# A change to a kernel

A Trainium2 kernel in raw Bass. Each change is traced through the code before it is run; then its result is given, and at the end why.

## The inputs

From the reference program:

~~~python
kernel_name = 'mk_lm_tower_d1_tok_ids1024_r4_81226e'
~~~

The reference program's inputs, by name, type and shape:

~~~text
x: int32 [32, 512]
L0_tok_weight: float32 [50257, 256]
L0_tok_keep_mask: float32 [50257, 1]
L0_attn_in_proj_w: float32 [768, 256]
L0_attn_conv_w: float32 [512, 1, 4]
L0_attn_conv_b: float32 [512]
L0_attn_x_proj_w: float32 [128, 512]
L0_attn_dt_proj_w: float32 [512, 512]
L0_attn_dt_proj_b: float32 [512]
L0_attn_A_log: float32 [512, 64]
L0_attn_D: float32 [512]
L0_attn_out_proj_w: float32 [256, 512]
L0_ffn_weight: float32 [256, 256]
L0_ffn_bias: float32 [256]
~~~

## The kernel

This version passes the check below. Parts that the changes do not touch are left out, as marked.

~~~python
from contextlib import ExitStack
import math
import concourse.bass as bass
from concourse import mybir
F32 = mybir.dt.float32
F32R = mybir.dt.float32r
F8 = mybir.dt.float8e4
I32 = mybir.dt.int32
ALU = mybir.AluOpType
ACT = mybir.ActivationFunctionType
AX = mybir.AxisListType
P = 128
LN_EPS = 1e-5
DECAY = 0.9
BLOCK = 32
FP6_MAX = 7.5
SCALE_FLOOR = 1e-30
OUT_SCALE = 0.25 * 0.1
TO_F8 = 2.0 ** -6
NUDGE = 2.0 ** -20
def lm_tower_kernel(nc, x, table, in_wT, conv_w, conv_b, dt_wT, dt_b, out_wT, ffn_w, ffn_b, turned, out):
    NSEQ, _, C = x.shape
    T = C * P
    D = table.shape[1] - 1
    DI = dt_wT.shape[0]
    TAPS = conv_w.shape[2]
    M = DI // P
    KD = D // P
    NB = D // BLOCK
    RING = 4
    assert T == 512 and KD == 2 and M == 4 and C == 4 and TAPS == 4 and NSEQ % RING == 0
    out_rows = out.rearrange("s (c p) d -> s p c d", p=P)
    with ExitStack() as ctx:
        def sb(name, shape, dt=F32):
            return ctx.enter_context(nc.sbuf_tensor(name, shape, dt))
        def psum(name, shape):
            return ctx.enter_context(nc.psum_tensor(name, shape, F32))
        def sem(name):
            return ctx.enter_context(nc.semaphore(name))
# ... lines 40 to 43 left out
        bias = sb("bias", [P, D])
# ... lines 45 to 48 left out
        ident = sb("ident", [P, P])
        decay = sb("decay", [P, T])
        neg_half = sb("neg_half", [P, C])
        ids = sb("ids", [P, 2, C], I32)
        rows = sb("rows", [P, RING, C, D + 1])
        h = rows[:, :, :, 0:D]
        n1 = sb("n1", [P, C, D])
# ... lines 56 to 68 left out
        turned_n = nc.dram_tensor("turned_n", (P, C * D), F32, kind="Internal").ap()
        xT_hi, xT_lo = sb("xT_hi", [P, KD, T], F32R), sb("xT_lo", [P, KD, T], F32R)
        stats1, stats2 = sb("stats1", [P, C, 6]), sb("stats2", [P, C, 6])
        mv1, mv2 = sb("mv1", [P, C, 2]), sb("mv2", [P, C, 2])
        ve1, ve2 = sb("ve1", [P, C]), sb("ve2", [P, C])
        nm1, nm2 = sb("nm1", [P, C]), sb("nm2", [P, C])
        rstd1, rstd2 = sb("rstd1", [P, C]), sb("rstd2", [P, C])
        nmr1, nmr2 = sb("nmr1", [P, C]), sb("nmr2", [P, C])
        amax, bscale, brecip = sb("amax", [P, C * NB]), sb("bscale", [P, C * NB]), sb("brecip", [P, C * NB])
        in_stage = g[:].rearrange("p m t -> p (m t)")[:, 0:KD * (DI + D)].rearrange("p (k o) -> p k o", k=KD)
# ... lines 79 to 87 left out
        Q = P // BLOCK
# ... lines 89 to 101 left out
        zeroed, ident_ready, const_ready = sem("zeroed"), sem("ident_ready"), sem("const_ready")
# ... lines 103 to 105 left out
        gate_b_ready = sem("gate_b_ready")
        ffn_step, ffn_t_psum, ffn_hi_ready, ffn_lo_ready = (
            sem(n) for n in ("ffn_step", "ffn_t_psum", "ffn_hi_ready", "ffn_lo_ready"))
        ids_loaded = [sem(f"ids_loaded{b}") for b in range(2)]
        gathered = [sem(f"gathered{b}") for b in range(RING)]
        stored = [sem(f"stored{b}") for b in range(2)]
        GATHERS = C * 16
        h_ready, bn1_done, aggr1_done, var1_ready, rstd1_ready, nmr1_ready, n1_ready, t1_psum = (
            sem(n) for n in ("h_ready", "bn1_done", "aggr1_done", "var1_ready", "rstd1_ready", "nmr1_ready",
                             "n1_ready", "t1_psum"))
        h_chunk, n1_chunk = sem("h_chunk"), sem("n1_chunk")
        nT_hi_ready, nT_lo_ready = sem("nT_hi_ready"), sem("nT_lo_ready")
        u_psum = [sem(f"u_psum{m}") for m in range(M)]
        tap3_done = [sem(f"tap3_done{m}") for m in range(M)]
        tap2_done = [sem(f"tap2_done{m}") for m in range(M)]
# ... lines 121 to 130 left out
        scan_ready = [sem(f"scan_ready{d}") for d in range(KD)]
        m_psum = [sem(f"m_psum{b}") for b in range(2)]
        h2_ready = [sem(f"h2_ready{b}") for b in range(2)]
        bn2_done, aggr2_done, var2_ready, rstd2_ready, nmr2_ready, n2_ready = (
            sem(n) for n in ("bn2_done", "aggr2_done", "var2_ready", "rstd2_ready", "nmr2_ready", "n2_ready"))
        amax_ready, bscale_ready, brecip_ready, q_ready, xd_ready, t2_psum = (
            sem(n) for n in ("amax_ready", "bscale_ready", "brecip_ready", "q_ready", "xd_ready", "t2_psum"))
        xb_ready = sem("xb_ready")
        turned_written, xT_loaded = sem("turned_written"), sem("xT_loaded")
        n_turned, n_written, nT_loaded = (sem(n) for n in ("n_turned", "n_written", "nT_loaded"))
        xT_hi_ready, xT_lo_ready = sem("xT_hi_ready"), sem("xT_lo_ready")
        bias_added, f_psum, result_ready = sem("bias_added"), sem("f_psum"), sem("result_ready")
        def f32(ap):
            return ap.bitcast(F32)
        def flat(ap):
            return ap.rearrange("p k t -> p (k t)")
        def by_token(xT_part):
            return flat(xT_part).rearrange("p (m a i) -> p m a i", a=Q, i=BLOCK)
        def later(v):
            return not isinstance(v, int) or v > 0
        class Step:
            def __init__(self, s, r, turn):
# ... lines 153 to 157 left out
                self.tail = not known or 0 <= s - 2 < NSEQ
                self.front = not known or s + 1 < NSEQ
                self.early = not known or s + 2 < NSEQ
                self.gather = not known or 0 <= s and s + 2 < NSEQ
                self.load = not known or 0 <= s and s + 3 < NSEQ
                self.first = known and s == 0
                self.second = known and s == 1
                self.by_block = not known or s - 1 < NSEQ - 2
                self.back_parts = (0, 1) if known and s - 1 == NSEQ - 1 else (None,)
                self.tail_parts = (0, 1) if known and s - 2 == NSEQ - 1 else (None,)
            def ring(self, k):
                return (self.r + k) % RING, self.turn + (self.r + k) // RING + 1
            def pair(self, k):
                return 2 * self.turn + (self.r + k) // 2 + 1
        def span(part):
            return slice(0, C) if part is None else slice(part * C // 2, (part + 1) * C // 2)
        def token_span(part):
            return slice(span(part).start * P, span(part).stop * P)
        def block_span(part):
            return slice(span(part).start * NB, span(part).stop * NB)
        def linear_psum(st):
            return psZ_chunks if st.back and not st.main else psO
        def turned_by_pe(s, part):
            return s - (NSEQ - 2) + 1 + (part or 0)
# ... lines 182 to 185 left out
        lead_in = Step(-1, -1 % RING, -1)
# ... lines 187 to 198 left out
        def _(sp):
            sp.dma_start(ids[:, 0, :], x[0]).then_inc(ids_loaded[0], 16)
            sp.dma_start(in_stage, in_wT.rearrange("(k p) o -> p k o", p=P)).then_inc(in_loaded, 16)
            sp.dma_start(ids[:, 1, :], x[1]).then_inc(ids_loaded[1], 16)
            sp.dma_start(fw, ffn_w.rearrange("(t p) k -> p t k", p=P)).then_inc(ffn_loaded, 16)
            sp.wait_ge(gathered[0], GATHERS)
            sp.dma_start(dt_stage[:], dt_wT.rearrange("(k p) o -> p k o", p=P)).then_inc(dt_loaded, 16)
            sp.dma_start(ow_stage[:], out_wT.rearrange("(k p) o -> p k o", p=P)).then_inc(ow_loaded, 16)
            sp.dma_start(cw[:], conv_w).then_inc(small_loaded, 16)
            sp.dma_start(cb[:], conv_b).then_inc(small_loaded, 16)
            sp.dma_start(dtb[:], dt_b).then_inc(small_loaded, 16)
            sp.dma_start(bias[:], ffn_b.partition_broadcast(P)).then_inc(bias_loaded, 16)
            sp.dma_start(ids[:, 0, :], x[2]).then_inc(ids_loaded[0], 16)
            def step(st):
                s = st.s
                if st.tail and st.main:
                    sp.wait_ge(xb_ready, s - 1)
                    sp.dma_start(turned, xb[:]).then_inc(turned_written, 16)
                    sp.wait_ge(turned_written, 16 * (s - 1))
                    for q in range(Q):
                        blocks = turned.rearrange("(a j) (q n) -> q j a n", a=Q, q=Q)[q]
                        sp.dma_start(xT[q * BLOCK:(q + 1) * BLOCK, :].rearrange("j (a n) -> j a n", a=Q),
                                     blocks).then_inc(xT_loaded, 16)
                if st.front:
                    sp.wait_ge(nT_lo_ready, s + 1)
                    sp.wait_ge(n_turned, s + 1)
                    sp.dma_start(turned_n, nb_blocks[:]).then_inc(n_written, 16)
                    sp.wait_ge(n_written, 16 * (s + 1))
                    for q in range(Q):
                        blocks = turned_n.rearrange("(a j) (q n) -> q j a n", a=Q, q=Q)[q]
                        sp.dma_start(nT[q * BLOCK:(q + 1) * BLOCK, :].rearrange("j (a n) -> j a n", a=Q),
                                     blocks).then_inc(nT_loaded, 16)
                if st.load:
                    ring, turn = st.ring(1)
                    sp.wait_ge(gathered[ring], GATHERS * turn)
                    sp.dma_start(ids[:, st.nb, :], x[s + 3]).then_inc(ids_loaded[st.nb], 16)
                if st.tail:
                    for part in st.tail_parts:
                        sp.wait_ge(result_ready, s - 1 + (part or 0))
                        sp.dma_start(out_rows[s - 2][:, span(part)],
                                     h2[:, st.b, span(part)]).then_inc(stored[st.b], 16)
            steps(sp, step)
            sp.wait_ge(stored[0], 16 * (NSEQ // 2))
            sp.wait_ge(stored[1], 16 * (NSEQ // 2 + 1))
        @block.gpsimd
        def _(pool):
            pool.memset(ident[:], 0.0).then_inc(zeroed, 1)
            pool.memset(decay[:], DECAY).then_inc(const_ready, 1)
            pool.memset(neg_half[:], -0.5).then_inc(const_ready, 1)
            pool.wait_ge(zeroed, 1)
            pool.affine_select(out=ident[:], in_=ident[:], compare_op=ALU.not_equal, fill=1.0, base=0,
                               pattern=[[-1, P]], channel_multiplier=1).then_inc(ident_ready, 1)
            def gather(b, ring, chunks):
                for c in chunks:
                    at = bass.IndirectOffsetOnAxis(ap=ids[:, b, c:c + 1], axis=0)
                    pool.indirect_dma_start(out=rows[:, ring, c, :], out_offset=None, in_=table,
                                            in_offset=at).then_inc(gathered[ring], 16)
            for n in range(2):
                pool.wait_ge(ids_loaded[n], 16)
                gather(n, n, range(C))
            pool.wait_ge(const_ready, 2)
            def step(st):
                s = st.s
                def split_g(m, s):
                    pool.wait_ge(g_hi_ready[m], s + 1)
                    if m == 0 and later(s):
                        pool.wait_ge(o_psum[1], s)
                    pool.tensor_tensor(g_lo[:, m, :], g[:, m, :], f32(g_hi[:, m, :]),
                                       ALU.subtract).then_inc(g_lo_ready[m], 1)
                def split_u(m):
                    pool.wait_ge(u_hi_ready[m], s + 1)
                    if m == 0 and later(s):
                        pool.wait_ge(z_psum[M - 1], s)
                    pool.tensor_tensor(u_lo[:, m, :], u[:, m, :], f32(u_hi[:, m, :]),
                                       ALU.subtract).then_inc(u_lo_ready[m], 1)
                def inverse_root1():
                    pool.wait_ge(var1_ready, s + 2)
                    if later(s + 1):
                        pool.wait_ge(n1_ready, s + 1)
                    pool.tensor_tensor(rstd1[:], ve1[:], neg_half[:], ALU.pow).then_inc(rstd1_ready, 1)
                    pool.wait_ge(rstd1_ready, s + 2)
                    pool.tensor_tensor(nmr1[:], nm1[:], rstd1[:], ALU.mult).then_inc(nmr1_ready, 1)
                def inverse_root2(part):
                    cs = span(part)
                    pool.wait_ge(var2_ready, s + (part or 0))
                    if later(s - 1):
                        pool.wait_ge(n2_ready, s - 1)
                    pool.tensor_tensor(rstd2[:, cs], ve2[:, cs], neg_half[:, cs],
                                       ALU.pow).then_inc(rstd2_ready, 1)
                    pool.wait_ge(rstd2_ready, s + (part or 0))
                    pool.tensor_tensor(nmr2[:, cs], nm2[:, cs], rstd2[:, cs], ALU.mult).then_inc(nmr2_ready, 1)
                def add_bias():
                    for part in st.tail_parts:
                        pool.wait_ge(n2_ready, s - 1 + (part or 0))
                        cs = h2[:, st.b, span(part)]
                        pool.tensor_tensor(cs, cs, bias[:].unsqueeze(1).to_broadcast([P, cs.shape[1], D]),
                                           ALU.add).then_inc(bias_added, 1)
                def split_xT():
                    pool.wait_ge(xT_hi_ready, s - 1)
                    pool.tensor_tensor(by_token(xT_lo[:]), xT_by_token, f32(by_token(xT_hi[:])),
                                       ALU.subtract).then_inc(xT_lo_ready, 1)
# ... lines 300 to 304 left out
                        for part in st.back_parts:
                            inverse_root2(part)
                    return
                if st.gather:
                    pool.wait_ge(ids_loaded[st.b], 16 * st.pair(2))
                    if later(s - 1):
                        pool.wait_ge(h2_ready[1], s - 1)
                if st.front:
                    inverse_root1()
                if st.back:
                    split_g(M - 1, s - 1)
                if st.gather:
                    gather(st.b, st.ring(2)[0], (0, 1))
                if st.main:
                    split_u(0)
                    split_u(1)
                if st.gather:
                    gather(st.b, st.ring(2)[0], (2, 3))
                if st.tail:
                    add_bias()
                if st.main:
                    split_u(2)
                    split_u(3)
                if st.tail:
                    split_xT()
                if st.back:
                    inverse_root2(None)
                if st.main:
                    split_g(0, s)
                    split_g(1, s)
                    split_g(2, s)
            step(lead_in)
            pool.wait_ge(dt_hi_ready, 1)
            pool.tensor_tensor(dt_lo[:], dt_stage[:], f32(dt_hi[:]), ALU.subtract).then_inc(dt_lo_ready, 1)
# ... lines 339 to 341 left out
        def _(act):
# ... lines 343 to 353 left out
            def step(st):
                s, nb = st.s, st.nb
                def first_tap(m):
                    act.wait_ge(u_psum[m], s + 1)
                    if later(s):
                        act.wait_ge(gated[m], s)
                    act.activation(u[:, m, :], u_psum_tile(st, m), ACT.Identity, bias=cb[:, m:m + 1],
                                   scale=cw[:, m, TAPS - 1:TAPS]).then_inc(tap3_done[m], 1)
                def split_u(m):
                    act.wait_ge(u_ready[m], s + 1)
                    if m == 0 and later(s):
                        act.wait_ge(z_psum[M - 1], s)
                    act.activation(u_hi[:, m, :], u[:, m, :], ACT.Copy).then_inc(u_hi_ready[m], 1)
                def tanh(m):
                    act.wait_ge(z_psum[m], s + 1)
                    act.activation(psZ[:, m % 2, :], psZ[:, m % 2, :], ACT.Tanh, bias=gate_b[:, m:m + 1],
                                   scale=0.5).then_inc(tanh_ready[m], 1)
                def split_g(m, s=s):
                    act.wait_ge(gated[m], s + 1)
                    if m == 0 and later(s):
                        act.wait_ge(o_psum[1], s)
                    act.activation(g_hi[:, m, :], g[:, m, :], ACT.Copy).then_inc(g_hi_ready[m], 1)
                def mask_rows(ahead):
                    ring, turn = st.ring(ahead)
                    act.wait_ge(gathered[ring], GATHERS * turn)
                    for c in range(C):
                        ins = act.activation(h[:, ring, c, :], h[:, ring, c, :], ACT.Copy,
                                             scale=rows[:, ring, c, D:D + 1])
                        if ahead == 1 and c < C - 1:
                            ins.then_inc(h_chunk, 1)
                    ins.then_inc(h_ready, 1)
                def normalise1():
                    ring = st.ring(1)[0]
                    act.wait_ge(nmr1_ready, s + 2)
                    if st.first:
                        act.wait_ge(t1_psum, 1)
                    elif st is not lead_in:
                        act.wait_ge(n_turned, s)
                    for c in range(C):
                        to, h_c = n1[:, c, :], h[:, ring, c, :]
                        if st is not lead_in:
                            to, h_c = n1_blocks[:, :, :, c, :], h_c.rearrange("p (k q j) -> p k q j", k=KD, q=Q)
                        ins = act.activation(to, h_c, ACT.Identity, bias=nmr1[:, c:c + 1],
                                             scale=rstd1[:, c:c + 1])
                        if st is lead_in and c < C - 1:
                            ins.then_inc(n1_chunk, 1)
                    ins.then_inc(n1_ready, 1)
                def normalise2(part):
                    act.wait_ge(nmr2_ready, s + (part or 0))
                    if later(s - 1):
                        act.wait_ge(q_ready, s - 1)
                    for c in range(C)[span(part)]:
                        if st.by_block:
                            to = n2_blocks[:, :, :, c, :]
                            h2_c = h2[:, nb, c, :].rearrange("p (k q j) -> p k q j", k=KD, q=Q)
                        else:
                            to, h2_c = n2[:, c, :], h2[:, nb, c, :]
                        ins = act.activation(to, h2_c, ACT.Identity, bias=nmr2[:, c:c + 1],
                                             scale=rstd2[:, c:c + 1])
                    ins.then_inc(n2_ready, 1)
                def split_xT():
                    if st.main:
                        act.wait_ge(xT_loaded, Q * 16 * (s - 1))
                        act.activation(by_token(xT_hi[:]), xT_by_token, ACT.Copy).then_inc(xT_hi_ready, 1)
                        return
                    for part in st.tail_parts:
                        act.wait_ge(t2_psum, turned_by_pe(s - 2, part))
                        t = token_span(part)
                        act.activation(xT_hi[:, :, t], xd_psum(part)[:, :, t], ACT.Copy).then_inc(xT_hi_ready, 1)
                def split_nT():
                    if st is lead_in:
                        act.wait_ge(t1_psum, 1)
                        act.activation(nT_hi[:, nb], psT[:], ACT.Copy).then_inc(nT_hi_ready, 1)
                        return
                    act.wait_ge(nT_loaded, Q * 16 * (s + 1))
                    if later(s):
                        act.wait_ge(m_psum[1], s)
                    act.activation(by_token(nT_hi[:, nb]), nT_by_token, ACT.Copy).then_inc(nT_hi_ready, 1)
                if st is lead_in:
                    mask_rows(1)
                    normalise1()
                    split_nT()
                    mask_rows(2)
                    return
                if not st.main:
                    if st.back:
# ... lines 440 to 451 left out
                if st.first:
                    first_tap(2)
                    first_tap(3)
                if st.front:
                    normalise1()
                split_u(0)
                split_u(1)
                if not st.first:
                    first_tap(2)
                    first_tap(3)
                split_u(2)
                if st.tail:
                    split_xT()
                split_u(3)
                if st.early:
                    mask_rows(2)
                if st.front:
                    split_nT()
                tanh(0)
                tanh(1)
                if st.back:
                    normalise2(None)
# ... lines 474 to 486 left out
        def _(dve):
            def blocks(ap):
                return ap.rearrange("p c (b k) -> p (c b) k", k=BLOCK)
            def spread(ap):
                return ap.unsqueeze(2).to_broadcast([P, ap.shape[1], BLOCK])
# ... lines 492 to 524 left out
            def choose_weight():
                dve.wait_ge(ffn_step, 11)
                dve.tensor_tensor(fd, fd, fabove, ALU.mult).then_inc(ffn_step, 1)
                dve.wait_ge(ffn_step, 12)
                dve.tensor_tensor(fq_low, fq_low, fd, ALU.add).then_inc(ffn_step, 1)
                dve.wait_ge(ffn_step, 13)
                dve.scalar_tensor_tensor(blocks(fw), blocks(fq_low), 1.0 / TO_F8, spread(bscale[:, 0:nw]),
                                         ALU.mult, ALU.mult).then_inc(ffn_step, 1)
# ... lines 533 to 535 left out
            def step(st):
                s, nb = st.s, st.nb
                taps_done = [0] * M
                def convolve(*order):
                    done = (tap3_done, tap2_done, tap1_done, u_ready)
                    for m in order:
                        taps_done[m] += 1
                        back = taps_done[m]
                        dve.wait_ge(done[back - 1][m], s + 1)
                        dve.scalar_tensor_tensor(u[:, m, back:T], u_psum_tile(st, m)[:, 0:T - back],
                                                 cw[:, m, TAPS - 1 - back:TAPS - back], u[:, m, back:T],
                                                 ALU.mult, ALU.add).then_inc(done[back][m], 1)
# ... lines 548 to 554 left out
                def statistics2(half):
                    dve.wait_ge(h2_ready[half], s)
                    for c in range(C)[span(half)]:
                        ins = dve.bn_stats(stats2[:, c, :], h2[:, nb, c, :])
                    if half == 1 or st.back_parts[0] is not None:
                        ins.then_inc(bn2_done, 1)
                def variance2(part):
                    dve.wait_ge(const_ready, 2)
                    dve.wait_ge(bn2_done, s + (part or 0))
                    for c in range(C)[span(part)]:
                        ins = dve.bn_aggr(mv2[:, c, :], stats2[:, c, :])
                    ins.then_inc(aggr2_done, 1)
                    dve.wait_ge(aggr2_done, s + (part or 0))
                    dve.tensor_scalar(nm2[:, span(part)], mv2[:, span(part), 0], -1.0, None, ALU.mult)
                    dve.tensor_scalar(ve2[:, span(part)], mv2[:, span(part), 1], LN_EPS, None,
                                      ALU.add).then_inc(var2_ready, 1)
                def block_max(part):
                    dve.wait_ge(n2_ready, s + (part or 0))
                    dve.tensor_reduce(amax[:, block_span(part)], blocks(n2[:, span(part)]), AX.X, ALU.max,
                                      apply_absolute_value=True).then_inc(amax_ready, 1)
                def block_scale(part):
                    bs = block_span(part)
                    dve.wait_ge(amax_ready, s + (part or 0))
                    dve.tensor_scalar(bscale[:, bs], amax[:, bs], 1.0 / FP6_MAX, SCALE_FLOOR, ALU.mult,
                                      ALU.max).then_inc(bscale_ready, 1)
                def inverse_scale(part):
                    bs = block_span(part)
                    if not st.main:
                        dve.wait_ge(t2_psum, turned_by_pe(s - 2, None))
                    dve.wait_ge(bscale_ready, s + (part or 0))
                    dve.reciprocal(brecip[:, bs], bscale[:, bs]).then_inc(brecip_ready, 1)
                def round_to_grid(part):
                    bs = block_span(part)
                    dve.wait_ge(const_ready, 2)
                    dve.wait_ge(brecip_ready, s + (part or 0))
                    dve.scalar_tensor_tensor(q8[:, bs], blocks(n2[:, span(part)]), TO_F8, spread(brecip[:, bs]),
                                             ALU.mult, ALU.mult, saturate=False).then_inc(q_ready, 1)
                def dequantise(part, own=True):
                    bs = block_span(part)
                    dve.wait_ge(const_ready, 2)
                    if own:
                        dve.wait_ge(q_ready, s + (part or 0))
                    dve.scalar_tensor_tensor(blocks(xd[:, span(part)]), q8[:, bs], 1.0 / TO_F8,
                                             spread(bscale[:, bs]), ALU.mult, ALU.mult).then_inc(xd_ready, 1)
                def split_xT(part, s=s):
                    t = token_span(part)
                    dve.wait_ge(xT_hi_ready, s - 1 + (part or 0))
                    dve.tensor_tensor(xT_lo[:, :, t], xd_psum(part)[:, :, t], f32(xT_hi[:, :, t]),
                                      ALU.subtract).then_inc(xT_lo_ready, 1)
                def add_linear(part):
                    cs = span(part)
                    dve.wait_ge(bias_added, s - 1 + (part or 0))
                    dve.wait_ge(f_psum, s - 1 + (part or 0))
                    dve.tensor_tensor(h2[:, st.b, cs], h2[:, st.b, cs], linear_psum(st)[:, cs, :],
                                      ALU.add).then_inc(result_ready, 1)
                def gate(m, s=s):
                    dve.wait_ge(tanh_ready[m], s + 1)
                    if later(s):
                        dve.wait_ge(g_lo_ready[m], s)
                    dve.scalar_tensor_tensor(g[:, m, :], psZ[:, m % 2, :], 3.0, u[:, m, :], ALU.add,
                                             ALU.mult).then_inc(gated[m], 1)
                def scan(d):
                    dve.wait_ge(o_psum[d], s)
                    if later(s - 1):
                        dve.wait_ge(m_psum[1], s - 1)
                    dve.tensor_tensor_scan(scanned[:, d, :], decay[:], psY[:, d, :], 0.0, ALU.mult,
                                           ALU.add).then_inc(scan_ready[d], 1)
# ... lines 622 to 647 left out
                        add_linear(0)
                        add_linear(1)
                    return
                def statistics1(ahead):
                    for c in range(C):
                        if ahead == 1 and c < C - 1:
                            dve.wait_ge(h_chunk, c + 1)
                        elif c in (0, C - 1):
                            dve.wait_ge(h_ready, s + ahead + 1)
                        ins = dve.bn_stats(stats1[:, c, :], h[:, st.ring(ahead)[0], c, :])
                    ins.then_inc(bn1_done, 1)
                def variance1(ahead):
                    dve.wait_ge(const_ready, 2)
                    dve.wait_ge(bn1_done, s + ahead + 1)
                    for c in range(C):
                        ins = dve.bn_aggr(mv1[:, c, :], stats1[:, c, :])
                    ins.then_inc(aggr1_done, 1)
                    dve.wait_ge(aggr1_done, s + ahead + 1)
                    if later(s + ahead):
                        dve.wait_ge(nmr1_ready, s + ahead)
                    dve.tensor_scalar(nm1[:], mv1[:, :, 0], -1.0, None, ALU.mult)
                    dve.tensor_scalar(ve1[:], mv1[:, :, 1], LN_EPS, None, ALU.add).then_inc(var1_ready, 1)
                def quantise():
                    block_scale(None)
                    inverse_scale(None)
                    round_to_grid(None)
                def turn_blocks():
                    dve.wait_ge(xd_ready, s - 1)
                    if later(s - 2):
                        dve.wait_ge(turned_written, 16 * (s - 2))
                    dve.transpose(xb[:], flat(xd[:])).then_inc(xb_ready, 1)
                def turn_n1():
                    dve.wait_ge(n1_ready, s + 2)
                    if later(s):
                        dve.wait_ge(n_written, 16 * s)
                    dve.transpose(nb_blocks[:], flat(n1[:])).then_inc(n_turned, 1)
                def split_nT():
                    dve.wait_ge(nT_hi_ready, s + 2)
                    if st is not lead_in:
                        dve.tensor_tensor(by_token(nT_lo[:, nb]), nT_by_token, f32(by_token(nT_hi[:, nb])),
                                          ALU.subtract).then_inc(nT_lo_ready, 1)
                        return
                    dve.tensor_tensor(nT_lo[:, nb], psT[:], f32(nT_hi[:, nb]), ALU.subtract).then_inc(nT_lo_ready, 1)
                if st is lead_in:
                    statistics1(1)
                    variance1(1)
                    weight_neighbours()
                    split_nT()
                    statistics1(2)
                    variance1(2)
                    return
                if st.tail:
                    dequantise(None, own=False)
                    turn_blocks()
                if st.back:
                    gate(M - 1, s - 1)
                convolve(0, 1, 0, 1, 0, 1)
                if st.front:
                    turn_n1()
                if st.back:
                    scan(0)
                    scan(1)
# ... lines 710 to 716 left out
                    statistics2(1)
                    variance2(None)
                if st.early:
                    statistics1(2)
                    variance1(2)
                gate(0)
                gate(1)
                if st.first:
                    choose_weight()
                if st.tail:
                    add_linear(None)
                if st.front:
                    split_nT()
                if st.back:
                    block_max(None)
                    quantise()
# ... lines 733 to 912 left out
def kernel(**inputs):
# ... lines 914 to 917 left out
    ids = np.asarray(inputs["x"])
# ... lines 919 to 935 left out
    for name, a in laid.items():
        a = np.ascontiguousarray(a)
        arrays[name] = a
        args.append(nc.dram_tensor(name, a.shape, mybir.dt.from_np(a.dtype), kind="ExternalInput").ap())
    d_model = laid["ffn_w"].shape[0]
    args.append(nc.dram_tensor("turned", (P, 4 * d_model), F32, kind="Internal").ap())
    args.append(nc.dram_tensor("out", (n_seq, n_tok, d_model), F32, kind="ExternalOutput").ap())
# ... lines 943 to 946 left out
~~~

## The check

Each version is built for the chip and then run in the instruction-level simulator with its race detector on. The run must end, and the outputs must be finite and agree with the reference within bounds. A version can fail by a data race, a semaphore race, a deadlock, NaN or inf, wrong values, a read of memory that it has not written, or a refusal by the build. The simulator fills memory that was never written with NaN and refuses most reads of bytes that still belong to an earlier tile.

## Change 1, to the kernel above

~~~diff
--- before.py
+++ after.py
@@ -15,6 +15,7 @@
 BLOCK = 32
 FP6_MAX = 7.5
 SCALE_FLOOR = 1e-30
+ROOT_SCALE = 1.0 / 16.0
 OUT_SCALE = 0.25 * 0.1
 TO_F8 = 2.0 ** -6
 NUDGE = 2.0 ** -20
@@ -28,7 +29,7 @@
     KD = D // P
     NB = D // BLOCK
     RING = 4
-    assert T == 512 and KD == 2 and M == 4 and C == 4 and TAPS == 4 and NSEQ % RING == 0
+    assert D * ROOT_SCALE ** 2 == 1.0 and T == 512 and KD == 2 and M == 4 and C == 4 and TAPS == 4 and NSEQ % RING == 0
     out_rows = out.rearrange("s (c p) d -> s p c d", p=P)
     with ExitStack() as ctx:
         def sb(name, shape, dt=F32):
@@ -49,7 +50,7 @@
         ident = sb("ident", [P, P])
         decay = sb("decay", [P, T])
         neg_half = sb("neg_half", [P, C])
-        ids = sb("ids", [P, 2, C], I32)
+        ids = sb("ids", [P, RING, C], I32)
         rows = sb("rows", [P, RING, C, D + 1])
         h = rows[:, :, :, 0:D]
         n1 = sb("n1", [P, C, D])
@@ -72,6 +73,9 @@
         mv1, mv2 = sb("mv1", [P, C, 2]), sb("mv2", [P, C, 2])
         ve1, ve2 = sb("ve1", [P, C]), sb("ve2", [P, C])
         nm1, nm2 = sb("nm1", [P, C]), sb("nm2", [P, C])
+        sum1, square1 = sb("sum1", [P, C]), sb("square1", [P, C])
+        minus_1, minus_mean, eps = sb("minus_1", [P, C]), sb("minus_mean", [P, C]), sb("eps", [P, C])
+        minus_mean_part, nm1_part = sb("minus_mean_part", [P, C]), sb("nm1_part", [P, C])
         rstd1, rstd2 = sb("rstd1", [P, C]), sb("rstd2", [P, C])
         nmr1, nmr2 = sb("nmr1", [P, C]), sb("nmr2", [P, C])
         amax, bscale, brecip = sb("amax", [P, C * NB]), sb("bscale", [P, C * NB]), sb("brecip", [P, C * NB])
@@ -106,7 +110,7 @@
         gate_b_ready = sem("gate_b_ready")
         ffn_step, ffn_t_psum, ffn_hi_ready, ffn_lo_ready = (
             sem(n) for n in ("ffn_step", "ffn_t_psum", "ffn_hi_ready", "ffn_lo_ready"))
-        ids_loaded = [sem(f"ids_loaded{b}") for b in range(2)]
+        ids_loaded = [sem(f"ids_loaded{b}") for b in range(RING)]
         gathered = [sem(f"gathered{b}") for b in range(RING)]
         stored = [sem(f"stored{b}") for b in range(2)]
         GATHERS = C * 16
@@ -114,6 +118,7 @@
             sem(n) for n in ("h_ready", "bn1_done", "aggr1_done", "var1_ready", "rstd1_ready", "nmr1_ready",
                              "n1_ready", "t1_psum"))
         h_chunk, n1_chunk = sem("h_chunk"), sem("n1_chunk")
+        mean1_ready, square1_ready = sem("mean1_ready"), sem("square1_ready")
         nT_hi_ready, nT_lo_ready = sem("nT_hi_ready"), sem("nT_lo_ready")
         u_psum = [sem(f"u_psum{m}") for m in range(M)]
         tap3_done = [sem(f"tap3_done{m}") for m in range(M)]
@@ -131,8 +136,8 @@
         scan_ready = [sem(f"scan_ready{d}") for d in range(KD)]
         m_psum = [sem(f"m_psum{b}") for b in range(2)]
         h2_ready = [sem(f"h2_ready{b}") for b in range(2)]
-        bn2_done, aggr2_done, var2_ready, rstd2_ready, nmr2_ready, n2_ready = (
-            sem(n) for n in ("bn2_done", "aggr2_done", "var2_ready", "rstd2_ready", "nmr2_ready", "n2_ready"))
+        bn2_done, aggr2_done, mean2_ready, var2_ready, rstd2_ready, nmr2_ready, n2_ready = (
+            sem(n) for n in ("bn2_done", "aggr2_done", "mean2_ready", "var2_ready", "rstd2_ready", "nmr2_ready", "n2_ready"))
         amax_ready, bscale_ready, brecip_ready, q_ready, xd_ready, t2_psum = (
             sem(n) for n in ("amax_ready", "bscale_ready", "brecip_ready", "q_ready", "xd_ready", "t2_psum"))
         xb_ready = sem("xb_ready")
@@ -158,9 +163,10 @@
                 self.tail = not known or 0 <= s - 2 < NSEQ
                 self.front = not known or s + 1 < NSEQ
                 self.early = not known or s + 2 < NSEQ
-                self.gather = not known or 0 <= s and s + 2 < NSEQ
-                self.load = not known or 0 <= s and s + 3 < NSEQ
+                self.gather = not known or s + 3 < NSEQ
+                self.load = not known or 0 <= s and s + 4 < NSEQ
                 self.first = known and s == 0
+                self.turn_ahead = (1, 2) if self.first else (2,) if self.early else ()
                 self.second = known and s == 1
                 self.by_block = not known or s - 1 < NSEQ - 2
                 self.back_parts = (0, 1) if known and s - 1 == NSEQ - 1 else (None,)
@@ -200,6 +206,7 @@
             sp.dma_start(ids[:, 0, :], x[0]).then_inc(ids_loaded[0], 16)
             sp.dma_start(in_stage, in_wT.rearrange("(k p) o -> p k o", p=P)).then_inc(in_loaded, 16)
             sp.dma_start(ids[:, 1, :], x[1]).then_inc(ids_loaded[1], 16)
+            sp.dma_start(ids[:, 2, :], x[2]).then_inc(ids_loaded[2], 16)
             sp.dma_start(fw, ffn_w.rearrange("(t p) k -> p t k", p=P)).then_inc(ffn_loaded, 16)
             sp.wait_ge(gathered[0], GATHERS)
             sp.dma_start(dt_stage[:], dt_wT.rearrange("(k p) o -> p k o", p=P)).then_inc(dt_loaded, 16)
@@ -208,7 +215,7 @@
             sp.dma_start(cb[:], conv_b).then_inc(small_loaded, 16)
             sp.dma_start(dtb[:], dt_b).then_inc(small_loaded, 16)
             sp.dma_start(bias[:], ffn_b.partition_broadcast(P)).then_inc(bias_loaded, 16)
-            sp.dma_start(ids[:, 0, :], x[2]).then_inc(ids_loaded[0], 16)
+            sp.dma_start(ids[:, 3, :], x[3]).then_inc(ids_loaded[3], 16)
             def step(st):
                 s = st.s
                 if st.tail and st.main:
@@ -219,19 +226,19 @@
                         blocks = turned.rearrange("(a j) (q n) -> q j a n", a=Q, q=Q)[q]
                         sp.dma_start(xT[q * BLOCK:(q + 1) * BLOCK, :].rearrange("j (a n) -> j a n", a=Q),
                                      blocks).then_inc(xT_loaded, 16)
-                if st.front:
-                    sp.wait_ge(nT_lo_ready, s + 1)
-                    sp.wait_ge(n_turned, s + 1)
+                for ahead in st.turn_ahead:
+                    sp.wait_ge(n_turned, s + ahead)
+                    sp.wait_ge(nT_lo_ready, s + ahead)
                     sp.dma_start(turned_n, nb_blocks[:]).then_inc(n_written, 16)
-                    sp.wait_ge(n_written, 16 * (s + 1))
+                    sp.wait_ge(n_written, 16 * (s + ahead))
                     for q in range(Q):
                         blocks = turned_n.rearrange("(a j) (q n) -> q j a n", a=Q, q=Q)[q]
                         sp.dma_start(nT[q * BLOCK:(q + 1) * BLOCK, :].rearrange("j (a n) -> j a n", a=Q),
                                      blocks).then_inc(nT_loaded, 16)
                 if st.load:
-                    ring, turn = st.ring(1)
+                    ring, turn = st.ring(0)
                     sp.wait_ge(gathered[ring], GATHERS * turn)
-                    sp.dma_start(ids[:, st.nb, :], x[s + 3]).then_inc(ids_loaded[st.nb], 16)
+                    sp.dma_start(ids[:, ring, :], x[s + 4]).then_inc(ids_loaded[ring], 16)
                 if st.tail:
                     for part in st.tail_parts:
                         sp.wait_ge(result_ready, s - 1 + (part or 0))
@@ -245,6 +252,10 @@
             pool.memset(ident[:], 0.0).then_inc(zeroed, 1)
             pool.memset(decay[:], DECAY).then_inc(const_ready, 1)
             pool.memset(neg_half[:], -0.5).then_inc(const_ready, 1)
+            pool.memset(minus_1[:], -1.0).then_inc(const_ready, 1)
+            pool.memset(minus_mean[:], -1.0 / D).then_inc(const_ready, 1)
+            pool.memset(minus_mean_part[:], -ROOT_SCALE / D).then_inc(const_ready, 1)
+            pool.memset(eps[:], LN_EPS).then_inc(const_ready, 1)
             pool.wait_ge(zeroed, 1)
             pool.affine_select(out=ident[:], in_=ident[:], compare_op=ALU.not_equal, fill=1.0, base=0,
                                pattern=[[-1, P]], channel_multiplier=1).then_inc(ident_ready, 1)
@@ -256,7 +267,7 @@
             for n in range(2):
                 pool.wait_ge(ids_loaded[n], 16)
                 gather(n, n, range(C))
-            pool.wait_ge(const_ready, 2)
+            pool.wait_ge(const_ready, 6)
             def step(st):
                 s = st.s
                 def split_g(m, s):
@@ -271,21 +282,31 @@
                         pool.wait_ge(z_psum[M - 1], s)
                     pool.tensor_tensor(u_lo[:, m, :], u[:, m, :], f32(u_hi[:, m, :]),
                                        ALU.subtract).then_inc(u_lo_ready[m], 1)
-                def inverse_root1():
-                    pool.wait_ge(var1_ready, s + 2)
-                    if later(s + 1):
-                        pool.wait_ge(n1_ready, s + 1)
+                def inverse_root1(ahead):
+                    pool.wait_ge(var1_ready, s + ahead + 1)
                     pool.tensor_tensor(rstd1[:], ve1[:], neg_half[:], ALU.pow).then_inc(rstd1_ready, 1)
-                    pool.wait_ge(rstd1_ready, s + 2)
+                    pool.wait_ge(rstd1_ready, s + ahead + 1)
                     pool.tensor_tensor(nmr1[:], nm1[:], rstd1[:], ALU.mult).then_inc(nmr1_ready, 1)
+                def mean1(ahead):
+                    pool.wait_ge(h_ready, s + ahead + 1)
+                    pool.tensor_tensor(nm1[:], sum1[:], minus_mean[:], ALU.mult)
+                    pool.tensor_tensor(nm1_part[:], sum1[:], minus_mean_part[:],
+                                       ALU.mult).then_inc(mean1_ready, 1)
+                def variance1(ahead):
+                    pool.wait_ge(square1_ready, s + ahead)
+                    pool.tensor_tensor(ve1[:], square1[:], eps[:], ALU.add).then_inc(var1_ready, 1)
                 def inverse_root2(part):
-                    cs = span(part)
-                    pool.wait_ge(var2_ready, s + (part or 0))
+                    cs, count = span(part), s + (part or 0)
+                    pool.wait_ge(aggr2_done, count)
                     if later(s - 1):
                         pool.wait_ge(n2_ready, s - 1)
+                    pool.tensor_tensor(nm2[:, cs], mv2[:, cs, 0], minus_1[:, cs], ALU.mult).then_inc(mean2_ready, 1)
+                    pool.tensor_tensor(ve2[:, cs], mv2[:, cs, 1], eps[:, cs], ALU.add).then_inc(var2_ready, 1)
+                    pool.wait_ge(var2_ready, count)
                     pool.tensor_tensor(rstd2[:, cs], ve2[:, cs], neg_half[:, cs],
                                        ALU.pow).then_inc(rstd2_ready, 1)
-                    pool.wait_ge(rstd2_ready, s + (part or 0))
+                    pool.wait_ge(mean2_ready, count)
+                    pool.wait_ge(rstd2_ready, count)
                     pool.tensor_tensor(nmr2[:, cs], nm2[:, cs], rstd2[:, cs], ALU.mult).then_inc(nmr2_ready, 1)
                 def add_bias():
                     for part in st.tail_parts:
@@ -305,34 +326,43 @@
                         for part in st.back_parts:
                             inverse_root2(part)
                     return
-                if st.gather:
-                    pool.wait_ge(ids_loaded[st.b], 16 * st.pair(2))
-                    if later(s - 1):
-                        pool.wait_ge(h2_ready[1], s - 1)
-                if st.front:
-                    inverse_root1()
+                def gather_ahead():
+                    ring, turn = st.ring(3)
+                    gather(ring, ring, range(C))
+                if st is lead_in:
+                    inverse_root1(1)
+                    pool.wait_ge(ids_loaded[2], 16)
+                    gather_ahead()
+                    mean1(2)
+                    return
+                if st.tail:
+                    add_bias()
                 if st.back:
                     split_g(M - 1, s - 1)
-                if st.gather:
-                    gather(st.b, st.ring(2)[0], (0, 1))
-                if st.main:
-                    split_u(0)
-                    split_u(1)
-                if st.gather:
-                    gather(st.b, st.ring(2)[0], (2, 3))
-                if st.tail:
-                    add_bias()
-                if st.main:
-                    split_u(2)
-                    split_u(3)
+                if st.first:
+                    variance1(1)
+                    inverse_root1(1)
+                if st.early:
+                    mean1(2)
+                split_u(0)
+                split_u(1)
+                if st.early:
+                    variance1(2)
+                    inverse_root1(2)
+                split_u(2)
+                split_u(3)
                 if st.tail:
                     split_xT()
+                if st.gather:
+                    ring, turn = st.ring(3)
+                    pool.wait_ge(ids_loaded[ring], 16 * turn)
                 if st.back:
                     inverse_root2(None)
-                if st.main:
-                    split_g(0, s)
-                    split_g(1, s)
-                    split_g(2, s)
+                if st.gather:
+                    gather_ahead()
+                split_g(0, s)
+                split_g(1, s)
+                split_g(2, s)
             step(lead_in)
             pool.wait_ge(dt_hi_ready, 1)
             pool.tensor_tensor(dt_lo[:], dt_stage[:], f32(dt_hi[:]), ALU.subtract).then_inc(dt_lo_ready, 1)
@@ -378,17 +408,26 @@
                     act.wait_ge(gathered[ring], GATHERS * turn)
                     for c in range(C):
                         ins = act.activation(h[:, ring, c, :], h[:, ring, c, :], ACT.Copy,
-                                             scale=rows[:, ring, c, D:D + 1])
+                                             scale=rows[:, ring, c, D:D + 1], accum_out=sum1[:, c:c + 1])
                         if ahead == 1 and c < C - 1:
                             ins.then_inc(h_chunk, 1)
                     ins.then_inc(h_ready, 1)
-                def normalise1():
-                    ring = st.ring(1)[0]
-                    act.wait_ge(nmr1_ready, s + 2)
-                    if st.first:
+                def n1_free(ahead):
+                    if st.first and ahead == 1:
                         act.wait_ge(t1_psum, 1)
-                    elif st is not lead_in:
-                        act.wait_ge(n_turned, s)
+                    else:
+                        act.wait_ge(n_turned, s + ahead - 1)
+                def square1_rows(ahead):
+                    ring = st.ring(ahead)[0]
+                    act.wait_ge(mean1_ready, s + ahead)
+                    n1_free(ahead)
+                    for c in range(C):
+                        ins = act.activation(n1[:, c, :], h[:, ring, c, :], ACT.Square, bias=nm1_part[:, c:c + 1],
+                                             scale=ROOT_SCALE, accum_out=square1[:, c:c + 1])
+                    ins.then_inc(square1_ready, 1)
+                def normalise1(ahead):
+                    ring = st.ring(ahead)[0]
+                    act.wait_ge(nmr1_ready, s + ahead + 1)
                     for c in range(C):
                         to, h_c = n1[:, c, :], h[:, ring, c, :]
                         if st is not lead_in:
@@ -431,9 +470,9 @@
                     act.activation(by_token(nT_hi[:, nb]), nT_by_token, ACT.Copy).then_inc(nT_hi_ready, 1)
                 if st is lead_in:
                     mask_rows(1)
-                    normalise1()
+                    normalise1(1)
+                    mask_rows(2)
                     split_nT()
-                    mask_rows(2)
                     return
                 if not st.main:
                     if st.back:
@@ -452,22 +491,26 @@
                 if st.first:
                     first_tap(2)
                     first_tap(3)
-                if st.front:
-                    normalise1()
+                    square1_rows(1)
                 split_u(0)
                 split_u(1)
+                if st.first:
+                    normalise1(1)
+                if st.early:
+                    mask_rows(2)
+                    square1_rows(2)
                 if not st.first:
                     first_tap(2)
                     first_tap(3)
-                split_u(2)
                 if st.tail:
                     split_xT()
+                split_u(2)
                 split_u(3)
                 if st.early:
-                    mask_rows(2)
+                    normalise1(2)
+                tanh(0)
                 if st.front:
                     split_nT()
-                tanh(0)
                 tanh(1)
                 if st.back:
                     normalise2(None)
@@ -559,15 +602,11 @@
                     if half == 1 or st.back_parts[0] is not None:
                         ins.then_inc(bn2_done, 1)
                 def variance2(part):
-                    dve.wait_ge(const_ready, 2)
+                    dve.wait_ge(const_ready, 6)
                     dve.wait_ge(bn2_done, s + (part or 0))
                     for c in range(C)[span(part)]:
                         ins = dve.bn_aggr(mv2[:, c, :], stats2[:, c, :])
                     ins.then_inc(aggr2_done, 1)
-                    dve.wait_ge(aggr2_done, s + (part or 0))
-                    dve.tensor_scalar(nm2[:, span(part)], mv2[:, span(part), 0], -1.0, None, ALU.mult)
-                    dve.tensor_scalar(ve2[:, span(part)], mv2[:, span(part), 1], LN_EPS, None,
-                                      ALU.add).then_inc(var2_ready, 1)
                 def block_max(part):
                     dve.wait_ge(n2_ready, s + (part or 0))
                     dve.tensor_reduce(amax[:, block_span(part)], blocks(n2[:, span(part)]), AX.X, ALU.max,
@@ -585,13 +624,13 @@
                     dve.reciprocal(brecip[:, bs], bscale[:, bs]).then_inc(brecip_ready, 1)
                 def round_to_grid(part):
                     bs = block_span(part)
-                    dve.wait_ge(const_ready, 2)
+                    dve.wait_ge(const_ready, 6)
                     dve.wait_ge(brecip_ready, s + (part or 0))
                     dve.scalar_tensor_tensor(q8[:, bs], blocks(n2[:, span(part)]), TO_F8, spread(brecip[:, bs]),
                                              ALU.mult, ALU.mult, saturate=False).then_inc(q_ready, 1)
                 def dequantise(part, own=True):
                     bs = block_span(part)
-                    dve.wait_ge(const_ready, 2)
+                    dve.wait_ge(const_ready, 6)
                     if own:
                         dve.wait_ge(q_ready, s + (part or 0))
                     dve.scalar_tensor_tensor(blocks(xd[:, span(part)]), q8[:, bs], 1.0 / TO_F8,
@@ -648,23 +687,21 @@
                         add_linear(0)
                         add_linear(1)
                     return
-                def statistics1(ahead):
+                def statistics1():
                     for c in range(C):
-                        if ahead == 1 and c < C - 1:
+                        if c < C - 1:
                             dve.wait_ge(h_chunk, c + 1)
-                        elif c in (0, C - 1):
-                            dve.wait_ge(h_ready, s + ahead + 1)
-                        ins = dve.bn_stats(stats1[:, c, :], h[:, st.ring(ahead)[0], c, :])
+                        else:
+                            dve.wait_ge(h_ready, 1)
+                        ins = dve.bn_stats(stats1[:, c, :], h[:, st.ring(1)[0], c, :])
                     ins.then_inc(bn1_done, 1)
-                def variance1(ahead):
-                    dve.wait_ge(const_ready, 2)
-                    dve.wait_ge(bn1_done, s + ahead + 1)
+                def variance1():
+                    dve.wait_ge(const_ready, 6)
+                    dve.wait_ge(bn1_done, 1)
                     for c in range(C):
                         ins = dve.bn_aggr(mv1[:, c, :], stats1[:, c, :])
                     ins.then_inc(aggr1_done, 1)
-                    dve.wait_ge(aggr1_done, s + ahead + 1)
-                    if later(s + ahead):
-                        dve.wait_ge(nmr1_ready, s + ahead)
+                    dve.wait_ge(aggr1_done, 1)
                     dve.tensor_scalar(nm1[:], mv1[:, :, 0], -1.0, None, ALU.mult)
                     dve.tensor_scalar(ve1[:], mv1[:, :, 1], LN_EPS, None, ALU.add).then_inc(var1_ready, 1)
                 def quantise():
@@ -676,10 +713,10 @@
                     if later(s - 2):
                         dve.wait_ge(turned_written, 16 * (s - 2))
                     dve.transpose(xb[:], flat(xd[:])).then_inc(xb_ready, 1)
-                def turn_n1():
-                    dve.wait_ge(n1_ready, s + 2)
-                    if later(s):
-                        dve.wait_ge(n_written, 16 * s)
+                def turn_n1(ahead):
+                    dve.wait_ge(n1_ready, s + ahead + 1)
+                    if not (st.first and ahead == 1):
+                        dve.wait_ge(n_written, 16 * (s + ahead - 1))
                     dve.transpose(nb_blocks[:], flat(n1[:])).then_inc(n_turned, 1)
                 def split_nT():
                     dve.wait_ge(nT_hi_ready, s + 2)
@@ -689,12 +726,10 @@
                         return
                     dve.tensor_tensor(nT_lo[:, nb], psT[:], f32(nT_hi[:, nb]), ALU.subtract).then_inc(nT_lo_ready, 1)
                 if st is lead_in:
-                    statistics1(1)
-                    variance1(1)
+                    statistics1()
+                    variance1()
                     weight_neighbours()
                     split_nT()
-                    statistics1(2)
-                    variance1(2)
                     return
                 if st.tail:
                     dequantise(None, own=False)
@@ -702,8 +737,8 @@
                 if st.back:
                     gate(M - 1, s - 1)
                 convolve(0, 1, 0, 1, 0, 1)
-                if st.front:
-                    turn_n1()
+                if st.first:
+                    turn_n1(1)
                 if st.back:
                     scan(0)
                     scan(1)
@@ -717,16 +752,15 @@
                     statistics2(1)
                     variance2(None)
                 if st.early:
-                    statistics1(2)
-                    variance1(2)
+                    turn_n1(2)
                 gate(0)
+                if st.front:
+                    split_nT()
                 gate(1)
                 if st.first:
                     choose_weight()
                 if st.tail:
                     add_linear(None)
-                if st.front:
-                    split_nT()
                 if st.back:
                     block_max(None)
                     quantise()
~~~

### Trace

1. Hunks in order.
- `ROOT_SCALE` and the assert: D = 256 is required.
- `ids` grows to RING slots. New [P, C] buffers: `sum1`, `square1`, three constants plus `eps`, and `nm1_part`.
- `ids_loaded` becomes four semaphores. `mean1_ready`, `square1_ready` and `mean2_ready` are new.
- `Step`: `gather` needs s+3, `load` needs s+4, and `turn_ahead` is new.
- SP: id loads are in ring slots; `turned_n`/`nT` traffic runs one item earlier.
- Pool: four more memsets; `mean1`, `variance1`, and the nm2/ve2 arithmetic; gathers move to item s+3.
- ACT: accumulator outputs, `square1_rows`, and `normalise1(2)`, reordered with the taps and `split_xT`.
- DVE: the steady statistics1/variance1 go, `turn_n1(2)` comes in, and `split_nT` moves after gate(0).

2. Constants. The increments on `const_ready` are decay, neg_half, minus_1, minus_mean, minus_mean_part and eps, six in all. `pool.wait_ge(const_ready, 6)` precedes `step(lead_in)`, so every constant is written before use. 256 · (1/16)² = 1, so the assert holds. Growth is about 150 bytes per partition.

3. Ids and gathers. SP loads x[0..3] into slots 0..3. The lead-in has r = 3, turn = -1; ring(3) gives slot 2 and turn 1, and Pool waits `ids_loaded[2]` at 16. Step 0 uses slot 3 at 16. Step 1 uses slot 0, turn 2, so 32; SP step 0 loaded x[4] there after `gathered[0]` reached 64. Step 5 uses slot 0, turn 3, 48, loaded by SP step 4. The last gather is at s = NSEQ-4 and the last load at s = NSEQ-5. The bounds of a run-time loop are in `steps`, which is left out. With NSEQ a multiple of 4 and the old x[s+3] in range, a four-step loop starting at 4 ends at NSEQ-5, so x[s+4] fits; nothing printed contradicts that.

4. Does the gather of item s+3 overwrite rows still being read? The slot holds item s-1, and the old `h2_ready` wait is gone. But `gather_ahead()` now follows `inverse_root2(None)`, with `pool.wait_ge(aggr2_done, count)`, count = s. DVE fires that after `statistics2` waited `h2_ready[half]` at s for both halves. At s = 1, item 4 enters slot 0 only after item 0 was added. For s = -1 and 0 the slots are fresh. The wait `aggr2_done` replaces the removed one, and is even one item stronger, as required.

5. Counts of the first norm.
- `h_ready`: 1 and 2 in the lead-in, then s+3 in step s.
- `mean1_ready`: lead-in 1, step s gives s+2. `square1_rows(1)` in step 0 waits 1; `square1_rows(2)` waits s+2.
- `square1_ready`: step 0 gives 1 and 2, step s gives s+2; `variance1(ahead)` waits s+ahead.
- `var1_ready`: DVE 1, Pool 2 and 3 in step 0, then s+3. `inverse_root1` waits s+ahead+1.
- `nmr1_ready` and `n1_ready` follow the same counts.
All agree.

6. Reuse of `sum1`. The lead-in masks item 0, then item 1. Between the two, `normalise1(1)` waits `nmr1_ready` 1, which derives from `h_ready` 1. Item 1's sum is read by Pool before `mean1_ready` 1, and ACT takes that wait in `square1_rows(1)` before step 0's `mask_rows(2)`. In step 5, `mask_rows(2)` follows step 4's wait on `mean1_ready` 6.

7. Reuse of `nm1_part`, `square1`, `nm1`, `rstd1` and `nmr1`. `mean1(2)` waits h_ready s+3, which ACT issues after its earlier squares. ACT rewrites `square1` after the next `mean1_ready`, which Pool issues after `variance1`. `inverse_root1` lost its `n1_ready` wait; `square1_ready` is issued by ACT after the previous `normalise1`, and ScalarE's queue is strict FIFO by the Trainium skill's PSUM page. `nm1` passes Pool to Pool on the same partitions, and `wait_ge(rstd1_ready...)` is on a later Pool instruction, so the GPSIMD page's warning about cores reading other cores' partitions is not touched.

8. Values and legality. (h/16 - sum/(16·256))² summed gives the variance; eps is added, then pow -0.5. `Square` takes a [P,1] bias, and the accumulator output is a feature of ACTIVATE in fp32. Pool touches only SBUF: `mv2`, `sum1`, `square1`.

9. `n1` as scratch. `n1_free(1)` in step 0 waits `t1_psum` 1; otherwise `n_turned` ≥ s+ahead-1. `n_turned` is 1, 2 in step 0 and s+2 in step s, so step 0 ahead 2 needs 1 and step 1 needs 2. `normalise1` overwrites the squares only after nmr1, which depends on square1_ready.

10. Turn path. `turn_n1(2)` waits `n_written` 16(s+1): step 0 gets 16 from ahead = 1, step 5 gets 96 from SP step 4. SP's write for item s+2 waits `nT_lo_ready` s+2, meaning items up to s+1 are split, so both `turned_n` and `nT` are free. ACT waits `nT_loaded` 64(s+1), and the next load cannot start before DVE's split of that item. Last: step NSEQ-3 turns item NSEQ-1, and step NSEQ-2 splits it.

11. Deadlock, step 0. ACT squares item 1, splits u0 and u1, and waits nmr1 2 from Pool, which needs only square1. DVE has convolved 0 and 1, then turns item 1, and SP loads it. ACT masks item 2; Pool means, splits u0/u1, does variance and root; ACT splits u2/u3, normalises; DVE turns item 2. Then tanh(0), gate(0), ACT split_nT, DVE split_nT, tanh(1), gate(1). SP's second turn needs `nT_lo_ready` 2, produced there. DVE's convolution of 2 and 3 is in left-out lines; the old order tanh(0) after split_u(3) requires it before gate(0), and those lines precede the printed `statistics2(1)`.

12. Middle step. ACT taps 2 and 3 after `square1_rows(2)`, whose mean1 comes after Pool's `split_g(M-1)` and `add_bias`; these need n2_ready s-1 and the previous item's gate, both earlier. SP's store follows its turn wait, which does not need that store. No cycle appears.

13. Is `xT_hi` free with `split_xT` before split_u(2)? `xT_loaded` at s-1 follows `xb_ready` s-1, which DVE issues after step s-1's `add_linear` waited `f_psum`. Closed.

14. `mv2` is now read by Pool. DVE rewrites it next step, after `block_max` waited `n2_ready` s, downstream of nmr2. In the halves case, counts s and s+1 touch different columns. `nm2` has `mean2_ready`; `ve2` has `var2_ready`. The non-main code is partly left out, but the printed counts fit.

15. DVE no longer waits `h_ready` for later items before its residual add, but its `n1_ready` waits in `turn_n1` lie behind the masking, steps earlier.

16. No fault is found. The riskiest access is the gather into item s-1's rows, closed by `pool.wait_ge(aggr2_done, count)`. Remaining doubt lies in left-out loop bounds and possible aliases of `nT` or `nb_blocks`. The forecast is a pass.

Verdict before the run: it passes the check (chance of passing: 83 in 100).

### Result

The version passed the check. It also gave the right result on a Trainium2 chip.

## Why change 1 passed

A near version failed with a data race:

~~~text
RaceCondition: Single-core race (core 0)
WRITE(turned_n) without proper synchronization with prior op READ(turned_n) that updates nT_loaded to 16, but this WRITE only waited on nT_loaded >= 0. Both are SDMA packets (numbered per (queue, engine) ring, over the whole run, in the order their producers registered them): prior is packets on HWDGE queue of SP (qSPDynamicHW) engines 0,1,2,3,4,5,6,7,8,9,10,11,12,13,14,15 (#13 on engine 0); current is packets on HWDGE queue of SP (qSPDynamicHW) engines 0,1,2,3,4,5,6,7,8,9,10,11,12,13,14,15 (#17 on engine 0): the two DMAs spray these bytes over their engines differently (or the simulator does  [cut]
[cut]
~~~

From that version to this one:

~~~diff
--- before.py
+++ after.py
@@ -229,7 +229,7 @@
                 for ahead in st.turn_ahead:
                     sp.wait_ge(n_turned, s + ahead)
+                    sp.wait_ge(nT_lo_ready, s + ahead)
                     sp.dma_start(turned_n, nb_blocks[:]).then_inc(n_written, 16)
                     sp.wait_ge(n_written, 16 * (s + ahead))
-                    sp.wait_ge(nT_lo_ready, s + ahead)
                     for q in range(Q):
                         blocks = turned_n.rearrange("(a j) (q n) -> q j a n", a=Q, q=Q)[q]
~~~

The tightest place is the DRAM buffer `turned_n`. It has one copy, and each item's write overwrites bytes that the previous item's four `nT` loads read. The SP queue does not order those DMAs: the Trainium skill's DMA page says that only the completion semaphore at its full count does.

`sp.wait_ge(nT_lo_ready, s + ahead)` before the write supplies that order. For ahead = 2 it asks for s+2. DVE's `split_nT` raises `nT_lo_ready` to s+2 after `nT_hi_ready` s+2, and ACT raises that after `nT_loaded` reached `Q * 16 * (s + 1)`, the loads of item s+1. For step 0, ahead = 1, there is no earlier load, and count 1 comes from the lead-in.

The near version had the same wait after the write and its `n_written` wait. Its write was then held by `n_turned`, whose turn waited for `n1_ready` and `n_written`, never for `nT_loaded`. The message says this: the READ "updates nT_loaded to 16", the WRITE "only waited on nT_loaded >= 0". The pair is likely step 0's second write against the first loads of item 1. The late wait protected `nT` alone. The unchanged kernel waited for `nT_lo_ready` before its write.

The trace in hindsight. The forecast was right. Step 10 decided it: "SP's write for item s+2 waits `nT_lo_ready` s+2", which frees both `turned_n` and `nT`. This is the line that the near version had too late. Step 16 ranked the gather into item s-1's rows as riskiest; step 4 closes that with `aggr2_done` at s. Recounted: six `const_ready` increments, `n_written` 96 in step 5, slot 0 at 48 in step 5. Steps 3, 11, 14 and 15 rested partly on left-out lines: the loop bounds, DVE's taps 2 and 3, the non-main code and the residual add. The pass settles these doubts for the simulator, and the chip's result was right too.

To carry over. When transfers through a single DRAM staging buffer are issued an item earlier, check that the wait for the previous item's loads stands before the overwriting DMA, not only before the DMAs that refill the SBUF target. Issue order on one queue does not order them when the two DMAs spray these bytes over their engines differently, as here.
